# Final weighted combine of the two expert outputs, split across the scalar, vector and GpSimd engines

A Trainium2 kernel in raw Bass, reviewed for correctness before it was run.

## The reference

~~~python
import numpy as np
import jax
import jax.numpy as jnp
def _softmax(x, axis=-1):
    return jax.nn.softmax(x, axis=axis)
def _gelu(x):
    return jax.nn.gelu(x, approximate=True)
def _silu(x):
    return jax.nn.silu(x)
def _sigmoid(x):
    return jax.nn.sigmoid(x)
def _layernorm(x, axis=-1, eps=1e-05):
    m = jnp.mean(x, axis=axis, keepdims=True)
    v = jnp.var(x, axis=axis, keepdims=True)
    return (x - m) / jnp.sqrt(v + eps)
def _scatter_add(tgt, idx, src, axis=0):
    return tgt.at[idx].add(src)
def _segment_sum(src, seg, n):
    return jax.ops.segment_sum(src, seg, n)
kernel_name = 'mk_vit_tower_d1_tok_img768_r4_a4e7ed'
def setup_inputs(seed: int=0):
    np.random.seed(seed)
    _w = jnp.asarray
    def _rec_inputs():
        import jax
        import jax.numpy as jnp
        _rk = jax.random.key(seed)
        x = -0.000596345 + 1.00056 * jax.random.normal(jax.random.fold_in(_rk, 1), (16, 3, 64, 64), jnp.float32)
        return x
    x = _rec_inputs()
    def _L0_tok_setup():
        import jax, jax.numpy as jnp
        import numpy as np
        B = 16
        IMG = 64
        CH = 3
        EMBED = 64
        GP = 16
        PRE = [1, 2, 4]
        N_LEVELS = 3
        FUSED = EMBED * N_LEVELS
        def hilbert_flat_indices(n):
            t = np.arange(n * n, dtype=np.int64)
            x = np.zeros(n * n, dtype=np.int64)
            y = np.zeros(n * n, dtype=np.int64)
            s = 1
            while s < n:
                rx = 1 & t // 2
                ry = 1 & (t ^ rx)
                swap = ry == 0
                flip = swap & (rx == 1)
                x = np.where(flip, s - 1 - x, x)
                y = np.where(flip, s - 1 - y, y)
                x2 = np.where(swap, y, x)
                y2 = np.where(swap, x, y)
                x, y = (x2, y2)
                x = x + s * rx
                y = y + s * ry
                t = t // 4
                s *= 2
            return y * n + x
        def _level(x, idx, W, b, p, gp):
            Bsz, C, H, _ = x.shape
            h = H // p
            t = x.reshape(Bsz, C, h, p, h, p).transpose(0, 2, 4, 3, 5, 1).reshape(Bsz, h * h, p * p * C)
            t = t[:, idx]
            t = t.reshape(Bsz, h * h // gp, gp * p * p * C)
            return t @ W.T + b
        def _interp_linear(x, n_out):
            L = x.shape[1]
            pos = (jnp.arange(n_out, dtype=jnp.float32) + 0.5) * (L / n_out) - 0.5
            pos = jnp.clip(pos, 0.0, L - 1)
            i0 = jnp.floor(pos).astype(jnp.int32)
            i1 = jnp.minimum(i0 + 1, L - 1)
            w = (pos - i0).astype(x.dtype)
            return x[:, i0] * (1.0 - w)[None, :, None] + x[:, i1] * w[None, :, None]
        key = jax.random.key(seed)
        ks = jax.random.split(key, 9)
        inp = {'x': jax.random.normal(ks[0], (B, CH, IMG, IMG), jnp.float32)}
        for i, p in enumerate(PRE):
            din = CH * p * p * GP
            inp[f'W{i}'] = jax.random.normal(ks[1 + 2 * i], (EMBED, din), jnp.float32) * din ** (-0.5)
            inp[f'b{i}'] = jax.random.normal(ks[2 + 2 * i], (EMBED,), jnp.float32) * 0.02
        inp['Wf'] = jax.random.normal(ks[7], (FUSED, FUSED), jnp.float32) * FUSED ** (-0.5)
        inp['bf'] = jax.random.normal(ks[8], (FUSED,), jnp.float32) * 0.02
        for i, p in enumerate(PRE):
            inp[f'idx{i}'] = jnp.asarray(hilbert_flat_indices(IMG // p), jnp.int32)
        return inp
    _L0_tok_all = _L0_tok_setup()
    _L0_tok_in = {k: v for k, v in _L0_tok_all.items() if k in ('W0', 'b0', 'W1', 'b1', 'W2', 'b2', 'Wf', 'bf', 'idx0', 'idx1', 'idx2')}
    del _L0_tok_all
    def _L0_attn_setup():
        import jax, jax.numpy as jnp
        import numpy as np
        EMBED = 192
        HEADS = 12
        HEAD_DIM = EMBED // HEADS
        LN_EPS = 1e-05
        key = jax.random.key(seed)
        k1, k2, k3 = jax.random.split(key, 3)
        B, T = (2, 1024)
        x = jax.random.normal(k1, (B, T, EMBED), dtype=jnp.float32)
        w_qkv = jax.random.normal(k2, (EMBED, 3 * EMBED), dtype=jnp.float32) * EMBED ** (-0.5)
        w_out = jax.random.normal(k3, (EMBED, EMBED), dtype=jnp.float32) * EMBED ** (-0.5)
        b_out = jnp.zeros((EMBED,), dtype=jnp.float32)
        ln_g = jnp.ones((EMBED,), dtype=jnp.float32)
        ln_b = jnp.zeros((EMBED,), dtype=jnp.float32)
        return {'x': x, 'w_qkv': w_qkv, 'w_out': w_out, 'b_out': b_out, 'ln_g': ln_g, 'ln_b': ln_b}
    _L0_attn_all = _L0_attn_setup()
    _L0_attn_in = {k: v for k, v in _L0_attn_all.items() if k in ('w_qkv', 'w_out', 'b_out', 'ln_g', 'ln_b')}
    del _L0_attn_all
    def _L0_ffn_setup():
        import jax, jax.numpy as jnp
        import numpy as np
        D_MODEL = 192
        N_EXPERTS = 16
        TOP_K = 2
        D_FF = 4 * D_MODEL
        B, L = (4, 512)
        key = jax.random.key(seed)
        ks = jax.random.split(key, 6)
        s_in = 1.0 / np.sqrt(D_MODEL)
        s_ff = 1.0 / np.sqrt(D_FF)
        x = jax.random.normal(ks[0], (B, L, D_MODEL), dtype=jnp.float32)
        Wr = jax.random.uniform(ks[1], (N_EXPERTS, D_MODEL), jnp.float32, -s_in, s_in)
        W1 = jax.random.uniform(ks[2], (N_EXPERTS, D_MODEL, D_FF), jnp.float32, -s_in, s_in)
        b1 = jax.random.uniform(ks[3], (N_EXPERTS, D_FF), jnp.float32, -s_in, s_in)
        W2 = jax.random.uniform(ks[4], (N_EXPERTS, D_FF, D_MODEL), jnp.float32, -s_ff, s_ff)
        b2 = jax.random.uniform(ks[5], (N_EXPERTS, D_MODEL), jnp.float32, -s_ff, s_ff)
        return {'x': x, 'Wr': Wr, 'W1': W1, 'b1': b1, 'W2': W2, 'b2': b2}
    _L0_ffn_all = _L0_ffn_setup()
    _L0_ffn_in = {k: v for k, v in _L0_ffn_all.items() if k in ('Wr', 'W1', 'b1', 'W2', 'b2')}
    del _L0_ffn_all
    return {'x': x, 'L0_tok_W0': _L0_tok_in['W0'], 'L0_tok_b0': _L0_tok_in['b0'], 'L0_tok_W1': _L0_tok_in['W1'], 'L0_tok_b1': _L0_tok_in['b1'], 'L0_tok_W2': _L0_tok_in['W2'], 'L0_tok_b2': _L0_tok_in['b2'], 'L0_tok_Wf': _L0_tok_in['Wf'], 'L0_tok_bf': _L0_tok_in['bf'], 'L0_tok_idx0': _L0_tok_in['idx0'], 'L0_tok_idx1': _L0_tok_in['idx1'], 'L0_tok_idx2': _L0_tok_in['idx2'], 'L0_attn_w_qkv': _L0_attn_in['w_qkv'], 'L0_attn_w_out': _L0_attn_in['w_out'], 'L0_attn_b_out': _L0_attn_in['b_out'], 'L0_attn_ln_g': _L0_attn_in['ln_g'], 'L0_attn_ln_b': _L0_attn_in['ln_b'], 'L0_ffn_Wr': _L0_ffn_in['Wr'], 'L0_ffn_W1': _L0_ffn_in['W1'], 'L0_ffn_b1': _L0_ffn_in['b1'], 'L0_ffn_W2': _L0_ffn_in['W2'], 'L0_ffn_b2': _L0_ffn_in['b2']}
def reference(x, L0_tok_W0, L0_tok_b0, L0_tok_W1, L0_tok_b1, L0_tok_W2, L0_tok_b2, L0_tok_Wf, L0_tok_bf, L0_tok_idx0, L0_tok_idx1, L0_tok_idx2, L0_attn_w_qkv, L0_attn_w_out, L0_attn_b_out, L0_attn_ln_g, L0_attn_ln_b, L0_ffn_Wr, L0_ffn_W1, L0_ffn_b1, L0_ffn_W2, L0_ffn_b2):
    import jax
    import jax.numpy as jnp
    def _L0_tok_ref(x, W0, b0, W1, b1, W2, b2, Wf, bf, idx0, idx1, idx2):
        import jax, jax.numpy as jnp
        import numpy as np
        B = 16
        IMG = 64
        CH = 3
        EMBED = 64
        GP = 16
        PRE = [1, 2, 4]
        N_LEVELS = 3
        FUSED = EMBED * N_LEVELS
        def hilbert_flat_indices(n):
            t = np.arange(n * n, dtype=np.int64)
            x = np.zeros(n * n, dtype=np.int64)
            y = np.zeros(n * n, dtype=np.int64)
            s = 1
            while s < n:
                rx = 1 & t // 2
                ry = 1 & (t ^ rx)
                swap = ry == 0
                flip = swap & (rx == 1)
                x = np.where(flip, s - 1 - x, x)
                y = np.where(flip, s - 1 - y, y)
                x2 = np.where(swap, y, x)
                y2 = np.where(swap, x, y)
                x, y = (x2, y2)
                x = x + s * rx
                y = y + s * ry
                t = t // 4
                s *= 2
            return y * n + x
        def _level(x, idx, W, b, p, gp):
            Bsz, C, H, _ = x.shape
            h = H // p
            t = x.reshape(Bsz, C, h, p, h, p).transpose(0, 2, 4, 3, 5, 1).reshape(Bsz, h * h, p * p * C)
            t = t[:, idx]
            t = t.reshape(Bsz, h * h // gp, gp * p * p * C)
            return t @ W.T + b
        def _interp_linear(x, n_out):
            L = x.shape[1]
            pos = (jnp.arange(n_out, dtype=jnp.float32) + 0.5) * (L / n_out) - 0.5
            pos = jnp.clip(pos, 0.0, L - 1)
            i0 = jnp.floor(pos).astype(jnp.int32)
            i1 = jnp.minimum(i0 + 1, L - 1)
            w = (pos - i0).astype(x.dtype)
            return x[:, i0] * (1.0 - w)[None, :, None] + x[:, i1] * w[None, :, None]
        Ws = [(idx0, W0, b0, PRE[0]), (idx1, W1, b1, PRE[1]), (idx2, W2, b2, PRE[2])]
        outs = [_level(x, idx, W, b, p, GP) for idx, W, b, p in Ws]
        n_tokens = outs[0].shape[1]
        outs = [outs[0]] + [_interp_linear(o, n_tokens) for o in outs[1:]]
        y = jnp.concatenate(outs, axis=-1)
        return y @ Wf.T + bf
    def _L0_attn_ref(x, w_qkv, w_out, b_out, ln_g, ln_b):
        import jax, jax.numpy as jnp
        import numpy as np
        EMBED = 192
        HEADS = 12
        HEAD_DIM = EMBED // HEADS
        LN_EPS = 1e-05
        B, T, E = x.shape
        qkv = jnp.einsum('bte,ef->btf', x, w_qkv)
        q, k, v = jnp.split(qkv, 3, axis=-1)
        def split_heads(t):
            return t.reshape(B, T, HEADS, HEAD_DIM).transpose(0, 2, 1, 3)
        q, k, v = map(split_heads, (q, k, v))
        scores = jnp.einsum('bhtd,bhsd->bhts', q, k) / jnp.sqrt(jnp.float32(HEAD_DIM))
        attn = jax.nn.softmax(scores, axis=-1)
        out = jnp.einsum('bhts,bhsd->bhtd', attn, v)
        out = out.transpose(0, 2, 1, 3).reshape(B, T, E)
        y = jnp.einsum('bte,ef->btf', out, w_out) + b_out
        mu = jnp.mean(y, axis=-1, keepdims=True)
        var = jnp.var(y, axis=-1, keepdims=True)
        y = (y - mu) * jax.lax.rsqrt(var + LN_EPS) * ln_g + ln_b
        return y
    def _L0_ffn_ref(x, Wr, W1, b1, W2, b2):
        import jax, jax.numpy as jnp
        import numpy as np
        D_MODEL = 192
        N_EXPERTS = 16
        TOP_K = 2
        D_FF = 4 * D_MODEL
        B, L = (4, 512)
        logits = jnp.einsum('bld,ed->ble', x, Wr)
        probs = jax.nn.softmax(logits, axis=-1)
        top_p, top_idx = jax.lax.top_k(probs, TOP_K)
        gating = jnp.sum(jax.nn.one_hot(top_idx, N_EXPERTS, dtype=probs.dtype) * top_p[..., None], axis=-2)
        gate_e = jnp.moveaxis(gating, -1, 0)
        def step(y, params):
            W1e, b1e, W2e, b2e, ge = params
            h = jax.nn.gelu(jnp.einsum('bld,df->blf', x, W1e) + b1e, approximate=False)
            out = jnp.einsum('blf,fd->bld', h, W2e) + b2e
            return (y + ge[..., None] * out, None)
        y0 = jnp.zeros_like(x)
        y, _ = jax.lax.scan(step, y0, (W1, b1, W2, b2, gate_e))
        return x + y
    h = _L0_tok_ref(x, L0_tok_W0, L0_tok_b0, L0_tok_W1, L0_tok_b1, L0_tok_W2, L0_tok_b2, L0_tok_Wf, L0_tok_bf, L0_tok_idx0, L0_tok_idx1, L0_tok_idx2)
    h = h + _L0_attn_ref(_layernorm(h, axis=-1), L0_attn_w_qkv, L0_attn_w_out, L0_attn_b_out, L0_attn_ln_g, L0_attn_ln_b)
    h = h + _L0_ffn_ref(_layernorm(h, axis=-1), L0_ffn_Wr, L0_ffn_W1, L0_ffn_b1, L0_ffn_W2, L0_ffn_b2)
    return h
_drawn_inputs = setup_inputs
def setup_inputs(seed=0):
    import zlib
    import numpy as np
    out = dict(_drawn_inputs(seed))
    spreads = {'L0_attn_b_out': (0.0, 0.1), 'L0_attn_ln_g': (1.0, 0.2), 'L0_attn_ln_b': (0.0, 0.1)}
    factors = {'L0_ffn_Wr': 3.468,
     'L0_ffn_W1': 3.513,
     'L0_ffn_b1': 8.0,
     'L0_ffn_W2': 3.254,
     'L0_ffn_b2': 8.0}
    for name, (base, spread) in spreads.items():
        noise = np.random.default_rng([zlib.crc32(name.encode()), seed]).standard_normal(out[name].shape)
        drawn = base * np.exp(spread * noise) if base else spread * noise
        out[name] = jnp.asarray(drawn.astype(out[name].dtype))
    for name, factor in factors.items():
        out[name] = (out[name] * factor).astype(out[name].dtype)
    return out
~~~

## The kernel before

This version passed the check below.

Parts that the change does not touch are left out, as marked.

~~~python
import concourse.bass as bass
from concourse import mybir
from contextlib import ExitStack
def vit_tower(nc, x0, x1, x2, w0t, w1t, w2t, b012, wft, bf, idx0, idx1, idx2, w_qkv, w_out, b_out, ln_g, ln_b,
              wrt, ew1, eb1, ew2, eb2, c_ident, c_tri, c_interp1, c_interp2, c_iota, out):
    fp32, bf16, i32 = mybir.dt.float32, mybir.dt.bfloat16, mybir.dt.int32
    ALU, ACT, AX = mybir.AluOpType, mybir.ActivationFunctionType, mybir.AxisListType
    ds = bass.ds
    P = 128
    B, T, E = out.shape
    TT = T // P
    NT = B * TT
    GP = 16
    C0, C1, C2 = (a.shape[1] // B for a in (x0, x1, x2))
    T1, T2 = idx1.shape[0] // GP, idx2.shape[0] // GP
    EM = w0t.shape[1]
    KH = E // 2
    HD, HEADS = 16, E // 16
    U, HU = 4, HEADS // 4
    HH = HEADS // 2
    NPART = 3
    QPART, KPART = (0, 1, 2, 0, 1, 0), (0, 0, 0, 1, 1, 2)
    KS = len(QPART) * HD
    KM = KS + NPART
    NX1, NX2 = GP * C1 // KH, GP * C2 // KH
    NE, _, FF = ew1.shape
    FC = FF // P
    TOPK = 2
    PAIRS = TOPK * NT
    NTILE = PAIRS + NE - 1
    CG = 8
    EPS = 1e-5
    SCALE = 1.0 / HD ** 0.5
    x2_d = nc.dram_tensor("x2_rows", ((NT + 1) * P, 2 * P), fp32).ap()
    g1_d = nc.dram_tensor("level1_patches", (idx1.shape[0], x1.shape[1]), fp32).ap()
    g2_d = nc.dram_tensor("level2_patches", (idx2.shape[0], x2.shape[1]), fp32).ap()
    qk_d = nc.dram_tensor("qk_parts", (2, 2, NPART, E, T), bf16).ap()
    KR, HC = E - P, FC // 2
    NTOK, FIRST = NT * P, NT * P + P
    pair_d = nc.dram_tensor("pair_rows", (FIRST + NTOK + NTILE * P, E), fp32).ap()
    ctx = ExitStack()
    with ctx:
        def sb(name, shape, dt=fp32):
            return ctx.enter_context(nc.sbuf_tensor(name, shape, dt))
        def ps(name, shape):
            return ctx.enter_context(nc.psum_tensor(name, shape, fp32))
        def sem(name):
            return ctx.enter_context(nc.semaphore(name))
# ... lines 49 to 191 left out
        w1c = [late([P, FF // 2]) for p in range(2)]
        w2b = [late([P, FC, E]) for p in range(2)]
        b2b = [late([P, E]) for p in range(2)]
        NB = 4
        xt = [late([P, 2 * P]) for b in range(NB)]
        r_df = late([P, NTILE])
        r_of = late([P, NTILE])
        t_src = late([P, NTILE], i32)
        t_dst = late([P, NTILE], i32)
        xtT = [late([P, 2, P]) for p in range(2)]
        hT = [late([P, FF]) for p in range(2)]
        ysum = [late([P, E]) for b in range(NB)]
        CT, NC = 4, NT // 4
        pair1 = carve(shared, n_shared)([P, NT, E])
        BK = ps("BK", [P, 8, 512])
        S, ST, M0, M1 = BK[:, 0:HU, :], BK[:, HU:2 * HU, :], BK[:, 6, :], BK[:, 7, :]
        H = [[BK[:, 2 * p + c // HC, c % HC * P:(c % HC + 1) * P] for c in range(FC)] for p in range(2)]
        XT = [BK[:, 4 + p, :] for p in range(2)]
        Y = [BK[:, 6 + p, 0:E] for p in range(2)]
        names = ("ld_const ld_idx0 ld_idx1 ld_idx2 ga0 ga1 ga2 ld_w dve_init pool_init ld_pad pool_xs "
                 "pe_xT pe_o12 pe_y pe_h pe_x1T pe_q pe_k pe_v pe_s pe_nmT pe_st pe_pv "
                 "pe_oT pe_onT pe_yat pe_x2T pe_lg act_xT act_o12 act_y act_x1T act_q act_k act_nmT act_exp "
                 "act_oT act_onT act_x2T dve_max pool_nmp pool_nm dve_on dve_rden dve_h dve_st1 dve_mv1 dve_x1 dve_q dve_k pool_q3 pool_k3 act_q2 act_k2 act_v "
                 "dve_yb dve_st2 dve_mv2 dve_yn dve_st3 dve_mv3 dve_x2 dve_lg pool_rs1 pool_rs2 pool_rs3 "
                 "ld_xs20 ld_xs21 st_g2 st_g1 ld_g1 st_qk0 st_qk1 ld_qk0 ld_qk1 ld_mx0 ld_mx1 pool_var1 pool_var2 pool_var3 pool_ln pool_h2 pool_r "
                 "r_dve r_ls r_exp r_cnt pe_rank pe_tot r_id r_tab r_meta oh_hi oh_lo oh_id oh_pe st_x2 "
                 "m_x0 m_x1 m_x2 m_x3 m_wa0 m_wa1 m_wb0 m_wb1 m_b0 m_b1 m_tr m_xT m_s1 m_gelu m_s2 m_y "
                 "m_sc0 m_sc1 m_sc2 m_sc3 ld_p0 ld_p1 ld_p2 ld_p3 ld_p4 ld_p5 ld_p6 ld_p7 c_first c_out "
                 "out_done ld_b1 pe_b1 dve_b1 r_hot").split()
        s = {n: sem(n) for n in names}
        N_QK = 16 * (NPART + len(KPART))
        n_const = 16 * 16
        block = ctx.enter_context(nc.Block())
        def over_images(eng, step):
            step(-2, 0, True, False, False, False, False)
            step(-1, 1, True, True, False, False, False)
            step(0, 0, True, True, True, False, False)
            step(1, 1, True, True, True, True, False)
            step(2, 0, True, True, True, True, True)
            with eng.Fori(1, B // 2 - 2) as k:
                step(2 * k + 1, 1, True, True, True, True, True)
                step(2 * k + 2, 0, True, True, True, True, True)
            step(B - 3, (B - 3) % 2, True, True, True, True, True)
            step(B - 2, (B - 2) % 2, False, True, True, True, True)
            step(B - 1, (B - 1) % 2, False, False, True, True, True)
            step(B, B % 2, False, False, False, True, True)
            step(B + 1, (B + 1) % 2, False, False, False, False, True)
        def apart(eng):
            eng.wait_ge(s["ld_const"], n_const)
        def more(n):
            return not isinstance(n, int) or n + 1 < B
        def half(i, p):
            return (i - p) // 2
        def wait_prev(eng, which, count):
            if not (isinstance(count, int) and count <= 0):
# ... lines 247 to 249 left out
        def moe_loads(sp):
# ... lines 251 to 257 left out
            def first(t, p):
                e, new = expert(t), fresh(t)
                wait_prev(sp, s["m_s1"], t - 1)
                rows = ew1[ds(e, 1), :, :].rearrange("a k f -> (a k) f")
                sp.dma_start(w1a[p][:, :], rows[0:P, :], cond=new).then_inc(s[f"m_wa{p}"], 16)
                for h in range(2):
                    sp.dma_start(w1c[p][h * KR:(h + 1) * KR, :], rows[P:E, h * (FF // 2):(h + 1) * (FF // 2)], cond=new) \
                        .then_inc(s[f"m_wa{p}"], 16)
            def second(t, p):
                e, new = expert(t), fresh(t)
                wait_prev(sp, s["m_s2"], t - 1)
                sp.dma_start(w2b[p][:, :, :], ew2[ds(e, 1), :, :].rearrange("a (c p) d -> p (a c) d", p=P),
                             cond=new) \
                    .then_inc(s[f"m_wb{p}"], 16)
                wait_prev(sp, s["m_y"], t - 1)
                sp.dma_start(b2b[p][:, :], eb2[ds(e, 1), :].rearrange("a d -> (a d)").partition_broadcast(P),
                             cond=new) \
                    .then_inc(s[f"m_b{p}"], 16)
            first(0, 0)
            for t in range(2):
                first(t + 1, (t + 1) % 2)
                second(t, t % 2)
            with sp.Fori(0, (NTILE - 3) // 4) as k:
                for j in range(4):
                    first(4 * k + j + 3, (j + 1) % 2)
                    second(4 * k + j + 2, j % 2)
            second(NTILE - 1, (NTILE - 1) % 2)
            for b in range(NB):
                sp.wait_ge(s[f"m_sc{b}"], 16 * ((NTILE - b + NB - 1) // NB))
            for c in range(NC):
                at = slice(c * CT, (c + 1) * CT)
                for dst, row in ((xrow, 0), (pair1, FIRST)):
                    sp.dma_start(dst[:, at, :], pair_d[row:row + NTOK, :].rearrange("(p t) e -> p t e", t=NT)[:, at, :]) \
                        .then_inc(s[f"ld_p{c}"], 16)
            for c in range(NC):
                sp.wait_ge(s["c_out"], c + 1)
                sp.dma_start(out.rearrange("b (t p) e -> p (b t) e", p=P)[:, c * CT:(c + 1) * CT, :],
                             hr[:, c * CT:(c + 1) * CT, :]).then_inc(s["out_done"], 16)
            sp.wait_ge(s["out_done"], 16 * NC)
        def moe_tensor(pe):
            pe.wait_ge(s["r_cnt"], 1)
            f = r_cnt[:, :, :].rearrange("p t e -> p (t e)")
            nc.tensor.matmul(M0, tri16[:, :], f, start=True, stop=True).then_inc(s["pe_rank"], 1)
            nc.tensor.matmul(M1, ones16[:, :], f, start=True, stop=True).then_inc(s["pe_tot"], 1)
            for c in range(PAIRS // CG):
                pe.wait_ge(s["oh_lo"], c + 1)
                pe.wait_ge(s["oh_id"], c + 1)
                for g in range(CG):
                    last = nc.tensor.matmul(BK[:, 0, 0:NTILE], oh_lo[c % 2][:, g, :], oh_v[c % 2][:, g, :],
                                            start=(c == 0 and g == 0), stop=(c == PAIRS // CG - 1 and g == CG - 1))
                last.then_inc(s["oh_pe"], 1)
            pe.wait_ge(s["ld_b1"], 16)
            pe.wait_ge(s["r_hot"], 1)
            for c in range(FC):
                last = nc.tensor.matmul(BK[:, 1, c * NTILE:(c + 1) * NTILE], b1r[:, c * P:(c + 1) * P], b1e[:, :],
                                        start=True, stop=True)
            last.then_inc(s["pe_b1"], 1)
            pe.wait_ge(s["r_meta"], 1)
            pe.wait_ge(s["dve_b1"], 1)
            def rows_T(q, r):
                t, p = 4 * q + r, r % 2
                pe.wait_ge(s[f"m_x{r}"], 16 * q + 16)
                wait_prev(pe, s["m_xT"], t - 1)
                for c in range(2):
# ... lines 322 to 324 left out
            def up(q, r):
# ... lines 326 to 332 left out
                for c in range(HC):
                    for h in range(2):
                        k = slice(h * KR, (h + 1) * KR)
                        last = nc.tensor.matmul(H[p][h * HC + c], w1c[p][k, c * P:(c + 1) * P], xtT[p][k, 1, :],
                                                start=False, stop=True, skip_group_check=True)
# ... lines 338 to 345 left out
                                            start=(c == 0), stop=(c == FC - 1))
                last.then_inc(s["m_s2"], 1)
            rows_T(0, 0)
            rows_T(0, 1)
            up(0, 0)
            up(0, 1)
            rows_T(0, 2)
            down(0, 0)
            with pe.Fori(0, (NTILE - 3) // 4) as k:
                for j in range(4):
                    up(*tile_at(k, j + 2))
                    rows_T(*tile_at(k, j + 3))
                    down(*tile_at(k, j + 1))
            up(*tile_at(0, NTILE - 1))
            down(*tile_at(0, NTILE - 2))
            down(*tile_at(0, NTILE - 1))
        def moe_scalar(act):
            act.wait_ge(s["r_ls"], 1)
            nc.scalar.activation(r_p[:, :, :], r_ls[:, :, :], ACT.Exp).then_inc(s["r_exp"], 1)
            act.wait_ge(s["dve_b1"], 1)
            for t in range(NTILE):
                p = t % 2
                act.wait_ge(s["m_s1"], t + 1)
                wait_prev(act, s["m_s2"], t - 1)
                for c in range(FC):
                    last = nc.scalar.activation(hT[p][:, c * P:(c + 1) * P], H[p][c], ACT.Gelu, bias=b1t[:, c, t:t + 1])
                last.then_inc(s["m_gelu"], 1)
        def moe_vector(dve):
            done = [0]
            def then(ins):
                done[0] += 1
                ins.then_inc(s["r_dve"], 1)
                dve.wait_ge(s["r_dve"], done[0])
            def over_e(a):
                return a.unsqueeze(2).to_broadcast([P, NT, NE])
            V = nc.vector
            dve.wait_ge(s["dve_lg"], B)
            then(V.tensor_reduce(r_mx[:, :], lg[:, :, :], AX.X, ALU.max))
            V.tensor_tensor(r_ls[:, :, :], lg[:, :, :], over_e(r_mx[:, :]), ALU.subtract).then_inc(s["r_ls"], 1)
            dve.wait_ge(s["r_exp"], 1)
            then(V.tensor_reduce(r_sum[:, :], r_p[:, :, :], AX.X, ALU.add))
            then(V.reciprocal(r_mx[:, :], r_sum[:, :]))
            then(V.tensor_tensor(r_p[:, :, :], r_p[:, :, :], over_e(r_mx[:, :]), ALU.mult))
            for k in range(TOPK):
                then(V.tensor_reduce(r_gate[k][:, :], r_p[:, :, :], AX.X, ALU.max))
                then(V.tensor_tensor(r_eq[:, :, :], r_p[:, :, :], over_e(r_gate[k][:, :]), ALU.is_equal))
                then(V.scalar_tensor_tensor(r_key[:, :, :], r_eq[:, :, :], -float(NE),
                                            iota[:, 0:NE].unsqueeze(1).to_broadcast([P, NT, NE]), ALU.mult, ALU.add))
                then(V.tensor_reduce(r_km[:, :], r_key[:, :, :], AX.X, ALU.min))
                then(V.tensor_tensor(r_hot[k][:, :, :], r_key[:, :, :], over_e(r_km[:, :]), ALU.is_equal))
                if k == 0:
                    then(V.scalar_tensor_tensor(r_p[:, :, :], r_hot[0][:, :, :], -2.0, r_p[:, :, :],
                                                ALU.mult, ALU.add))
            V.tensor_tensor(r_cnt[:, :, :], r_hot[0][:, :, :], r_hot[1][:, :, :], ALU.add).then_inc(s["r_cnt"], 1)
            V.tensor_copy(r_pad[:, :], padid_i[:, :])
            V.tensor_copy(eid[:, :], eid_i[:, :])
            V.tensor_copy(r_id[:, 0, :], tokid_i[:, :])
            then(V.tensor_scalar(r_id[:, 1, :], tokid_i[:, :], float(FIRST), None, ALU.add))
            dve.wait_ge(s["pe_tot"], 1)
            tot = M1.rearrange("p (t e) -> p t e", e=NE)
            then(V.tensor_copy(r_ta[0][:, :, :], tot))
            a, b, sh = 0, 1, 1
            while sh < NT:
                V.tensor_copy(r_ta[b][:, 0:sh, :], r_ta[a][:, 0:sh, :])
                then(V.tensor_tensor(r_ta[b][:, sh:NT, :], r_ta[a][:, sh:NT, :], r_ta[a][:, 0:NT - sh, :], ALU.add))
                a, b, sh = b, a, 2 * sh
            then(V.tensor_scalar(r_ci[:, :], r_ta[a][:, NT - 1, :], float(P - 1), None, ALU.add))
            then(V.tensor_scalar(r_ti[:, :], r_ci[:, :], P.bit_length() - 1, None, ALU.arith_shift_right))
            then(V.tensor_copy(r_tn[:, :], r_ti[:, :]))
            then(V.tensor_copy(r_te[0][:, :], r_tn[:, :]))
            c, d, sh = 0, 1, 1
            while sh < NE:
                V.tensor_copy(r_te[d][:, 0:sh], r_te[c][:, 0:sh])
                then(V.tensor_tensor(r_te[d][:, sh:NE], r_te[c][:, sh:NE], r_te[c][:, 0:NE - sh], ALU.add))
                c, d, sh = d, c, 2 * sh
            ends = r_te[c]
            then(V.tensor_tensor(r_base[:, :], ends[:, :], r_tn[:, :], ALU.subtract))
            then(V.scalar_tensor_tensor(r_sl[:, :, :], r_base[:, :].unsqueeze(1).to_broadcast([P, NT, NE]), float(P),
                                        r_ta[a][:, :, :], ALU.mult, ALU.add))
            then(V.tensor_tensor(r_sl[:, :, :], r_sl[:, :, :], tot, ALU.subtract))
            dve.wait_ge(s["pe_rank"], 1)
# ... lines 427 to 435 left out
            for c in range(PAIRS // CG):
                b, at = c % 2, slice(c * CG, (c + 1) * CG)
                if c == 2:
                    then(V.tensor_tensor(r_tt[:, :, :], ends[:, :].unsqueeze(1).to_broadcast([P, NTILE, NE]),
                                         iota[:, 0:NTILE].unsqueeze(2).to_broadcast([P, NTILE, NE]), ALU.is_le))
                    then(V.tensor_reduce(r_tf[:, :], r_tt[:, :, :], AX.X, ALU.add))
                    then(V.tensor_scalar(r_tf[:, :], r_tf[:, :], float(NE - 1), None, ALU.min))
                    V.tensor_tensor(r_new[:, 2:NTILE], r_tf[:, 2:NTILE], r_tf[:, 0:NTILE - 2], ALU.not_equal)
# ... lines 444 to 447 left out
                V.tensor_tensor(oh_hi[b][:, :, :], iota[:, 0:NTILE].unsqueeze(1).to_broadcast([P, CG, NTILE]),
                                hi[:, at].unsqueeze(2).to_broadcast([P, CG, NTILE]), ALU.is_equal) \
                    .then_inc(s["oh_hi"], 1)
                if c >= 2:
                    dve.wait_ge(s["oh_pe"], c - 1)
                V.tensor_tensor(oh_lo[b][:, :, :], iota[:, :].unsqueeze(1).to_broadcast([P, CG, P]),
                                lo[:, at].unsqueeze(2).to_broadcast([P, CG, P]), ALU.is_equal) \
                    .then_inc(s["oh_lo"], 1)
            dve.wait_ge(s["oh_pe"], PAIRS // CG)
            then(V.tensor_scalar(r_emp[:, :], BK[:, 0, 0:NTILE], 0.0, None, ALU.is_equal))
            then(V.tensor_tensor(r_emp[:, :], r_emp[:, :], r_pad[:, :], ALU.mult))
            then(V.scalar_tensor_tensor(r_df[:, :], BK[:, 0, 0:NTILE], -1.0, r_emp[:, :], ALU.add, ALU.add))
            then(V.tensor_scalar(r_of[:, :], r_df[:, :], float(FIRST), float(FIRST), ALU.is_ge, ALU.mult))
            then(V.tensor_tensor(r_of[:, :], r_df[:, :], r_of[:, :], ALU.subtract))
            V.tensor_scalar(t_src[:, :], r_of[:, :], float(NTOK), None, ALU.min).then_inc(s["r_meta"], 1)
            V.tensor_copy(t_dst[:, :], r_df[:, :]).then_inc(s["r_meta"], 1)
            dve.wait_ge(s["pe_b1"], 1)
            V.tensor_copy(b1t[:, :, :], BK[:, 1, 0:FC * NTILE].rearrange("p (c t) -> p c t", t=NTILE)) \
                .then_inc(s["dve_b1"], 1)
            def rows_T(q, r):
                t, p = 4 * q + r, r % 2
                dve.wait_ge(s["m_tr"], t + 1)
                wait_prev(dve, s["m_s1"], t - 1)
                V.tensor_copy(xtT[p][:, :, :], XT[p][:, 0:2 * P].rearrange("p (c t) -> p c t", c=2)) \
                    .then_inc(s["m_xT"], 1)
            def biased(q, r):
                t, p = 4 * q + r, r % 2
                dve.wait_ge(s["m_s2"], t + 1)
                dve.wait_ge(s[f"m_b{p}"], 32 * q + 16 * (r // 2) + 16)
                wait_prev(dve, s[f"m_sc{r}"], 16 * q)
                V.tensor_tensor(ysum[r][:, :], Y[p], b2b[p][:, :], ALU.add).then_inc(s["m_y"], 1)
            for t in range(3):
                rows_T(0, t)
            for t in range(4):
                biased(0, t)
                rows_T(*tile_at(0, t + 3))
            with dve.Fori(1, (NTILE - 3) // 4) as k:
                for j in range(4):
                    biased(k, j)
                    rows_T(*tile_at(k, j + 3))
            for t in range(NTILE - 3, NTILE):
                biased(*tile_at(0, t))
            for c in range(NC):
                dve.wait_ge(s[f"ld_p{c}"], 32)
                for k, rows in ((0, xrow), (1, pair1)):
                    for t in range(c * CT, (c + 1) * CT):
                        last = V.scalar_tensor_tensor(hr[:, t, :], rows[:, t, :], r_gate[k][:, t:t + 1], hr[:, t, :],
                                                      ALU.mult, ALU.add)
                    last.then_inc(s["c_out" if k else "c_first"], 1)
                    if k == 0:
                        dve.wait_ge(s["c_first"], c + 1)
        def moe_gpsimd(pool):
            tok = r_id[:, :, :].rearrange("p k t -> p (k t)")
            for c in range(PAIRS // CG):
                pool.wait_ge(s["oh_hi"], c + 1)
                if c >= 2:
                    pool.wait_ge(s["oh_pe"], c - 1)
                nc.gpsimd.tensor_tensor(oh_v[c % 2][:, :, :], oh_hi[c % 2][:, :, :],
                                        tok[:, c * CG:(c + 1) * CG].unsqueeze(2).to_broadcast([P, CG, NTILE]),
                                        ALU.mult).then_inc(s["oh_id"], 1)
            pool.wait_ge(s["r_meta"], 2)
            pool.wait_ge(s["ld_pad"], 16)
            pool.wait_ge(s["st_x2"], 32)
            def rows(t):
                if t >= NB:
                    pool.wait_ge(s["m_tr"], t - NB + 1)
                nc.gpsimd.indirect_dma_start(xt[t % NB][:, :], None, x2_d,
                                             bass.IndirectOffsetOnAxis(t_src[:, t:t + 1], 0)) \
                    .then_inc(s[f"m_x{t % NB}"], 16)
            def place(t):
                pool.wait_ge(s["m_y"], t + 1)
                nc.gpsimd.indirect_dma_start(pair_d, bass.IndirectOffsetOnAxis(t_dst[:, t:t + 1], 0),
                                             ysum[t % NB][:, :], None).then_inc(s[f"m_sc{t % NB}"], 16)
            for t in range(NB):
                rows(t)
            for t in range(NTILE):
                if t + NB < NTILE:
                    rows(t + NB)
                place(t)
        @block.sync
        def _(sp):
            sp.dma_start(i0[:, :, :], idx0.rearrange("(c p g) -> p c g", c=TT, g=GP)).then_inc(s["ld_idx0"], 16)
            sp.dma_start(i2[:, :], idx2.rearrange("(p c) -> p c", p=P)).then_inc(s["ld_idx2"], 16)
            sp.dma_start(i1[:, :], idx1.rearrange("(p c) -> p c", p=P)).then_inc(s["ld_idx1"], 16)
            consts = [
                (ident[:, :], c_ident), (tri[:, :], c_tri), (iota[:, :], c_iota),
                (w1s[:, :, :], w1t.rearrange("(c p) e -> p c e", p=KH)),
                (w2s[:, :, :], w2t.rearrange("(c p) e -> p c e", p=KH)),
                (bias01[:, :], b012[0:P, :]), (bias2[:, :], b012[P:P + EM, :]),
                (wfa[:, :], wft[0:P, :]), (wfb[0:EM, :], wft[P:E, :]), (wfb[EM:EM + 1, :], bf),
                (wqkv[:, :, :], w_qkv.rearrange("(c p) n -> p c n", p=KH)),
                (wo[:, :, :], w_out.rearrange("(c p) n -> p c n", p=KH)),
                (wr[:, :, :], wrt.rearrange("(c p) n -> p c n", p=KH)),
                (bout_b[:, :], b_out.partition_broadcast(P)), (lng_b[:, :], ln_g.partition_broadcast(P)),
                (lnb_b[:, :], ln_b.partition_broadcast(P)),
            ]
            for dst, src in consts:
                sp.dma_start(dst, src).then_inc(s["ld_const"], 16)
            sp.dma_start(b1r[:, :], eb1).then_inc(s["ld_b1"], 16)
            sp.wait_ge(s["dve_init"], 1)
            for dst, src in ((bd[0:GP * C0, 0:EM], w0t), (rr[P - T1:P, :], c_interp1), (rr2[0:T2, :], c_interp2)):
                sp.dma_start(dst, src).then_inc(s["ld_w"], 16)
            sp.wait_ge(s["pool_init"], 4)
            sp.dma_start(x2_d[NT * P:NT * P + P, :], padrow[:, :]).then_inc(s["ld_pad"], 16)
            def a_mx(i, p, v):
                sp.wait_ge(s["act_nmT"], 2 * i + v + 1)
                sp.dma_start(qs[p][KS:KM, v * HH:(v + 1) * HH, :], nmT[:, v, :]).then_inc(s[f"ld_mx{v}"], 16)
            def st_qk(n, p, which):
                apart(sp)
                sp.wait_ge(s["pool_k3" if which else "pool_q3"], n + 1)
                sp.dma_start(qk_d[p, which].rearrange("b (c r) t -> r b c t", r=KH), qk[:, which, :, :, :]) \
                    .then_inc(s[f"st_qk{p}"], 16)
            def ld_qk(p, m, which):
                sp.wait_ge(s[f"st_qk{p}"], 32 * m + 16 * which + 16)
                src = qk_d[p, which]
                if which:
                    for at, part in enumerate(KPART):
                        sp.dma_start(ks[p][at * HD:(at + 1) * HD, :, :],
                                     src[part].rearrange("(d h) t -> d h t", d=HD)).then_inc(s[f"ld_qk{p}"], 16)
                    return
                at = 0
                for nq in range(NPART, 0, -1):
                    sp.dma_start(qs[p][at * HD:(at + nq) * HD, :, :],
                                 src[0:nq].rearrange("b (d h) t -> b d h t", d=HD)).then_inc(s[f"ld_qk{p}"], 16)
                    at += nq
            def f_xs2(n, p):
                wait_prev(sp, s["pe_xT"], n - 1)
# ... lines 575 to 603 left out
            rows = x2_d[0:NTOK, :].rearrange("(p t) e -> p t e", t=NT)
            sp.dma_start(rows[:, :, 0:E], xrow[:, :, :]).then_inc(s["st_x2"], 16)
            sp.dma_start(rows[:, :, E:2 * P], xrow[:, :, P:E]).then_inc(s["st_x2"], 16)
            moe_loads(sp)
        @block.tensor
        def _(pe):
# ... lines 610 to 745 left out
            def step(i, p, ta, tb, att, clo, fin):
# ... lines 747 to 784 left out
                if att:
                    pe.wait_ge(s["dve_yb"], j + 1) if clo else pe.wait_ge(s["act_nmT"], 2 * i + 1)
                    a_nmT(i, 1)
                    a_st(i, p, 1)
# ... lines 789 to 815 left out
                if att:
                    a_st(i, p, 3)
                    pe.wait_ge(s["dve_lg"], j2 + 1) if fin else pe.wait_ge(s["act_oT"], U * i + 2)
                    a_pv(i, p, 2)
            over_images(pe, step)
            moe_tensor(pe)
        @block.scalar
        def _(act):
            act.wait_ge(s["ld_const"], n_const)
            def f_xT(n):
                act.wait_ge(s["pe_xT"], n + 1)
                wait_prev(act, s["pe_y"], n)
                nc.scalar.activation(rr[0:GP * C0, :], M0[0:GP * C0, 0:T], ACT.Copy)
                nc.scalar.activation(x12T[:, :], M0[0:KH, T:2 * T], ACT.Copy).then_inc(s["act_xT"], 1)
            def f_o12(n):
                act.wait_ge(s["pe_o12"], n + 1)
                nc.scalar.activation(bd[P - T1:P, EM:2 * EM], M0[P - T1:P, 0:EM], ACT.Copy)
                nc.scalar.activation(bd2[0:T2, :], M0[0:T2, EM:2 * EM], ACT.Copy) \
                    .then_inc(s["act_o12"], 1)
            def f_y(n):
                act.wait_ge(s["pe_y"], n + 1)
                wait_prev(act, s["pe_h"], n)
                nc.scalar.activation(y01[:, :], M0[:, 0:T], ACT.Identity, bias=bias01[:, :])
                nc.scalar.activation(y2[0:EM, :], M0[0:EM, T:2 * T], ACT.Identity, bias=bias2[:, :]) \
                    .then_inc(s["act_y"], 1)
            def f_x1T(n):
                act.wait_ge(s["pe_x1T"], n + 1)
                wait_prev(act, s["pe_v"], n)
                nc.scalar.activation(x1T[:, :, :].rearrange("p c t -> p (c t)"), M0[0:KH, :], ACT.Copy) \
                    .then_inc(s["act_x1T"], 1)
            def f_qk(n, p, which, scale, ready, done):
                act.wait_ge(ready, n + 1)
                if which == 0:
                    wait_prev(act, s[f"st_qk{1 - p}"], 32 * half(n + 1, 1 - p))
                nc.scalar.activation(qk[:, which, 0, :, :].rearrange("p h t -> p (h t)"), M0[0:KH, :], ACT.Copy,
                                     scale=scale).then_inc(done, 1)
            def f_qk2(n, which, ready, done):
                act.wait_ge(ready, n + 1)
                nc.scalar.activation(qk[:, which, 1, :, :].rearrange("p h t -> p (h t)"), qkr[which][:, :], ACT.Copy) \
                    .then_inc(done, 1)
            def f_v(n, p):
                act.wait_ge(s["pe_v"], n + 1)
                wait_prev(act, s["pe_pv"], U * (n - 1))
                nc.scalar.activation(v[p][:, :, :, 0:HD],
                                     M0[:, 0:TT * E].rearrange("p (t h d) -> p t h d", t=TT, d=HD), ACT.Copy) \
                    .then_inc(s["act_v"], 1)
            def a_nmT(i, v):
                act.wait_ge(s["pe_nmT"], 2 * i + v + 1)
                nc.scalar.activation(nmT[:, v, :], M1[0:NPART * HH, 0:T], ACT.Copy).then_inc(s["act_nmT"], 1)
            def a_exp(i, u):
                act.wait_ge(s["pe_st"], U * i + u + 1)
                wait_prev(act, s["pe_pv"], U * i + u - 1)
                nc.scalar.activation(pT[u % 2][:, :, :], ST[:, :, :], ACT.Exp).then_inc(s["act_exp"], 1)
            def a_oT(i, u):
                act.wait_ge(s["pe_pv"], U * i + u + 1)
                if u == 0:
                    wait_prev(act, s["pe_oT"], TT * i)
                nc.scalar.activation(oT[:, u, :], M1[0:HU * 32, 0:T], ACT.Copy).then_inc(s["act_oT"], 1)
            def b_onT(j):
                act.wait_ge(s["pe_onT"], j + 1)
                wait_prev(act, s["pe_yat"], j)
                nc.scalar.activation(onT[:, :], M1[0:KH, :], ACT.Copy).then_inc(s["act_onT"], 1)
            def b_x2T(j):
                act.wait_ge(s["pe_x2T"], j + 1)
                wait_prev(act, s["pe_lg"], j)
                nc.scalar.activation(x2T[:, :], M1[0:KH, :], ACT.Copy).then_inc(s["act_x2T"], 1)
            def step(i, p, ta, tb, att, clo, fin):
                n2, n, j, j2 = i + 2, i + 1, i - 1, i - 2
# ... lines 884 to 923 left out
        def _(dve):
# ... lines 925 to 962 left out
            def f_x1(n):
                dve.wait_ge(s["pool_rs1"], n + 1)
                wait_prev(dve, s["pe_x1T"], n)
                normalize(lambda t: xn1[:, t, :], lambda t: hr[:, ds(TT * n + t, 1), :].rearrange("p a e -> p (a e)"),
                          mv1, rs1).then_inc(s["dve_x1"], 1)
            def f_qk(n, which, scale, ready, done):
                dve.wait_ge(ready, n + 1)
                nc.vector.scalar_tensor_tensor(qkr[which][:, :], M0[0:KH, :], scale,
                                               qk[:, which, 0, :, :].rearrange("p h t -> p (h t)"),
                                               ALU.mult, ALU.subtract).then_inc(done, 1)
            def a_max(i, u):
                dve.wait_ge(s["pe_s"], U * i + u + 1)
# ... lines 975 to 1057 left out
        def _(pool):
            nc.gpsimd.memset(mhalf[:, :], -0.5)
            nc.gpsimd.memset(epsc[:, :], EPS)
            nc.gpsimd.memset(padrow[:, :], 0.0).then_inc(s["pool_init"], 1)
            pool.wait_ge(s["pool_init"], 1)
            nc.gpsimd.iota(eid_i[:, :], [[1, 1]], base=0, channel_multiplier=1).then_inc(s["pool_init"], 1)
            nc.gpsimd.iota(padid_i[:, :], [[P, NTILE]], base=FIRST + NTOK + 1, channel_multiplier=1) \
                .then_inc(s["pool_init"], 1)
            nc.gpsimd.iota(tokid_i[:, :], [[1, NT]], base=1, channel_multiplier=NT).then_inc(s["pool_init"], 1)
            pool.wait_ge(s["ld_idx2"], 16)
            for c in range(T2 * GP // P):
# ... lines 1069 to 1089 left out
            def rsqrt(rs, mv, var, ready, free, added, done, n):
                pool.wait_ge(ready, n + 1)
                wait_prev(pool, free, n)
                nc.gpsimd.tensor_tensor(var[:, :], mv[:, :, 1], epsc[:, :], ALU.add).then_inc(added, 1)
                pool.wait_ge(added, n + 1)
                nc.gpsimd.tensor_tensor(rs[:, :], var[:, :], mhalf[:, :], ALU.pow).then_inc(done, 1)
            def f_qk3(n, which, ready, done):
                pool.wait_ge(ready, n + 1)
# ... lines 1098 to 1100 left out
            def a_nm(i, v):
# ... lines 1102 to 1104 left out
                one = ones[:, 0:TT * HH].rearrange("p (t h) -> p t h", t=TT)
                nc.gpsimd.tensor_tensor(nm[:, v, :, 0, :], m, one, ALU.mult).then_inc(s["pool_nmp"], 1)
                pool.wait_ge(s["pool_nmp"], at + 1)
                nc.gpsimd.tensor_tensor(rest, m, nm[:, v, :, 0, :], ALU.subtract).then_inc(s["pool_nmp"], 1)
                pool.wait_ge(s["pool_nmp"], at + 2)
                nc.gpsimd.tensor_tensor(nm[:, v, :, 1, :], rest, one, ALU.mult).then_inc(s["pool_nmp"], 1)
                pool.wait_ge(s["pool_nmp"], at + 3)
                nc.gpsimd.tensor_tensor(nm[:, v, :, 2, :], rest, nm[:, v, :, 1, :], ALU.subtract) \
                    .then_inc(s["pool_nm"], 1)
            def step(i, p, ta, tb, att, clo, fin):
# ... lines 1115 to 1123 left out
                if clo:
# ... lines 1125 to 1127 left out
                    nc.gpsimd.tensor_tensor(yg[:, :, :], yn[:, :, :], lng_b[:, :].unsqueeze(1).to_broadcast([P, TT, E]),
                                            ALU.mult).then_inc(s["pool_ln"], 1)
                    pool.wait_ge(s["pool_ln"], 2 * j + 1)
                    nc.gpsimd.tensor_tensor(yl[:, :, :], yg[:, :, :], lnb_b[:, :].unsqueeze(1).to_broadcast([P, TT, E]),
                                            ALU.add).then_inc(s["pool_ln"], 1)
                    pool.wait_ge(s["pool_ln"], 2 * j + 2)
                    nc.gpsimd.tensor_tensor(hj, hj, yl[:, :, :], ALU.add).then_inc(s["pool_h2"], 1)
                    apart(pool)
                    pool.wait_ge(s["pool_h2"], j + 1)
                if fin:
                    hj2 = hr[:, ds(TT * j2, TT), :]
                    pool.wait_ge(s["dve_x2"], j2 + 1)
                    nc.gpsimd.tensor_copy(xrow[:, ds(TT * j2, TT), :], x2c[:, :, :])
                    nc.gpsimd.tensor_tensor(hj2, hj2, x2c[:, :, :], ALU.add).then_inc(s["pool_r"], 1)
                if ta:
                    rsqrt(rs1, mv1, var1, s["dve_mv1"], s["dve_x1"], s["pool_var1"], s["pool_rs1"], n2)
# ... lines 1144 to 1161 left out
def kernel(**inputs):
# ... lines 1163 to 1168 left out
    B, C, H, _ = x.shape
    T, P = 256, 128
# ... lines 1171 to 1177 left out
    arrays = {
# ... lines 1179 to 1189 left out
        "c_iota": np.tile(np.arange(P, dtype=np.float32), (P, 1)),
# ... lines 1191 to 1193 left out
    args = [nc.dram_tensor(n, v.shape, mybir.dt.from_np(v.dtype), kind="ExternalInput").ap()
            for n, v in arrays.items()]
    args.append(nc.dram_tensor("out", (B, T, 192), mybir.dt.float32, kind="ExternalOutput").ap())
# ... lines 1197 to 1200 left out
~~~

## The change

The last stage adds each token's two gated expert rows to the residual in `hr`. Formerly the vector engine did both multiply-adds alone. Now the scalar engine multiplies the second row by its gate in place in `pair1`, while the vector engine folds the first row, its gate and the residual into `xrow`. The closing add goes to GpSimd for three tiles of each four-tile chunk and to the vector engine for the fourth, so the three engines overlap behind the loads and the output stores.

~~~diff
--- before.py
+++ after.py
@@ -215,9 +215,9 @@
                  "dve_yb dve_st2 dve_mv2 dve_yn dve_st3 dve_mv3 dve_x2 dve_lg pool_rs1 pool_rs2 pool_rs3 "
                  "ld_xs20 ld_xs21 st_g2 st_g1 ld_g1 st_qk0 st_qk1 ld_qk0 ld_qk1 ld_mx0 ld_mx1 pool_var1 pool_var2 pool_var3 pool_ln pool_h2 pool_r "
                  "r_dve r_ls r_exp r_cnt pe_rank pe_tot r_id r_tab r_meta oh_hi oh_lo oh_id oh_pe st_x2 "
                  "m_x0 m_x1 m_x2 m_x3 m_wa0 m_wa1 m_wb0 m_wb1 m_b0 m_b1 m_tr m_xT m_s1 m_gelu m_s2 m_y "
-                 "m_sc0 m_sc1 m_sc2 m_sc3 ld_p0 ld_p1 ld_p2 ld_p3 ld_p4 ld_p5 ld_p6 ld_p7 c_first c_out "
+                 "m_sc0 m_sc1 m_sc2 m_sc3 ld_p0 ld_p1 ld_p2 ld_p3 ld_p4 ld_p5 ld_p6 ld_p7 c_first c_second c_out c_pool "
                  "out_done ld_b1 pe_b1 dve_b1 r_hot").split()
         s = {n: sem(n) for n in names}
         N_QK = 16 * (NPART + len(KPART))
         n_const = 16 * 16
@@ -290,8 +290,9 @@
                     sp.dma_start(dst[:, at, :], pair_d[row:row + NTOK, :].rearrange("(p t) e -> p t e", t=NT)[:, at, :]) \
                         .then_inc(s[f"ld_p{c}"], 16)
             for c in range(NC):
                 sp.wait_ge(s["c_out"], c + 1)
+                sp.wait_ge(s["c_pool"], c + 1)
                 sp.dma_start(out.rearrange("b (t p) e -> p (b t) e", p=P)[:, c * CT:(c + 1) * CT, :],
                              hr[:, c * CT:(c + 1) * CT, :]).then_inc(s["out_done"], 16)
             sp.wait_ge(s["out_done"], 16 * NC)
         def moe_tensor(pe):
@@ -369,8 +370,13 @@
                 wait_prev(act, s["m_s2"], t - 1)
                 for c in range(FC):
                     last = nc.scalar.activation(hT[p][:, c * P:(c + 1) * P], H[p][c], ACT.Gelu, bias=b1t[:, c, t:t + 1])
                 last.then_inc(s["m_gelu"], 1)
+            for c in range(NC):
+                act.wait_ge(s[f"ld_p{c}"], 32)
+                for t in range(c * CT, (c + 1) * CT):
+                    last = nc.scalar.activation(pair1[:, t, :], pair1[:, t, :], ACT.Copy, scale=r_gate[1][:, t:t + 1])
+                last.then_inc(s["c_second"], 1)
         def moe_vector(dve):
             done = [0]
             def then(ins):
                 done[0] += 1
@@ -488,15 +494,16 @@
             for t in range(NTILE - 3, NTILE):
                 biased(*tile_at(0, t))
             for c in range(NC):
                 dve.wait_ge(s[f"ld_p{c}"], 32)
-                for k, rows in ((0, xrow), (1, pair1)):
-                    for t in range(c * CT, (c + 1) * CT):
-                        last = V.scalar_tensor_tensor(hr[:, t, :], rows[:, t, :], r_gate[k][:, t:t + 1], hr[:, t, :],
-                                                      ALU.mult, ALU.add)
-                    last.then_inc(s["c_out" if k else "c_first"], 1)
-                    if k == 0:
-                        dve.wait_ge(s["c_first"], c + 1)
+                for t in range(c * CT, (c + 1) * CT):
+                    last = V.scalar_tensor_tensor(xrow[:, t, :], xrow[:, t, :], r_gate[0][:, t:t + 1], hr[:, t, :],
+                                                  ALU.mult, ALU.add)
+                last.then_inc(s["c_first"], 1)
+                dve.wait_ge(s["c_first"], c + 1)
+                dve.wait_ge(s["c_second"], c + 1)
+                t = (c + 1) * CT - 1
+                V.tensor_tensor(hr[:, t, :], xrow[:, t, :], pair1[:, t, :], ALU.add).then_inc(s["c_out"], 1)
         def moe_gpsimd(pool):
             tok = r_id[:, :, :].rearrange("p k t -> p (k t)")
             for c in range(PAIRS // CG):
                 pool.wait_ge(s["oh_hi"], c + 1)
@@ -523,8 +530,13 @@
             for t in range(NTILE):
                 if t + NB < NTILE:
                     rows(t + NB)
                 place(t)
+            for c in range(NC):
+                pool.wait_ge(s["c_first"], c + 1)
+                pool.wait_ge(s["c_second"], c + 1)
+                at = slice(c * CT, (c + 1) * CT - 1)
+                nc.gpsimd.tensor_tensor(hr[:, at, :], xrow[:, at, :], pair1[:, at, :], ALU.add).then_inc(s["c_pool"], 1)
         @block.sync
         def _(sp):
             sp.dma_start(i0[:, :, :], idx0.rearrange("(c p g) -> p c g", c=TT, g=GP)).then_inc(s["ld_idx0"], 16)
             sp.dma_start(i2[:, :], idx2.rearrange("(p c) -> p c", p=P)).then_inc(s["ld_idx2"], 16)
~~~

## The check

The check is the build for the chip, then a run in the instruction-level simulator with its race detector on. The run must end, and the outputs must be finite and agree with the reference within bounds. The ways it can end:

A. it passes
B. a data race: two accesses to the same memory (SBUF, PSUM or DRAM) that nothing orders, a PSUM bank conflict among them
C. a semaphore race: a wait that different increments can meet, or an increment or clear that is not ordered with a wait and can change what the wait sees
D. deadlock or hang: instructions wait on each other for ever, whether the build finds the cycle, the simulator stops, or the run times out
E. NaN or inf turns up in an output or on the way
F. wrong values: finite, but they differ from the reference by more than the check allows
G. a read of memory that was never written or still holds another tile's data, or an access out of bounds
H. the build refuses the kernel: no space, an operand or instruction that the hardware rules do not allow, or a check of the builder such as low-precision accumulation
I. the chip stops the program with an error

## The review, before the run

Real sizes: B = 16 and TT = 2, so NT = 32, CT = 4 and NC = 8. The eight semaphores `ld_p0` to `ld_p7` match NC.

**`pair1`.** SP's DMA writes each chunk. ACT then scales it in place after `act.wait_ge(s[f"ld_p{c}"], 32)`. Each `ld_p{c}` gets exactly two increments of 16, so 32 means both rows have landed. DVE and Pool read after `c_second` reaches c + 1, and ACT raises it once per chunk on the last of four activations. The engine completes in order, the same idiom as the unchanged `m_gelu`.

`pair1` is carved from `shared`, so it may lie over expert weights or routing tables. The DMA already wrote all of it before the change, after the `m_sc` waits. Those waits follow m_gelu, m_s2, m_y and the scatter. ACT's new write comes after that DMA, so no older user can still be live.

**`xrow`.** DVE now overwrites it in place, tile by tile, after the same wait for 32. Its earlier reader, the `st_x2` store, is finished: Pool waits for `st_x2` at 32 before gathering, and SP reloads `xrow` only after the scatters. Pool reads tiles 4c to 4c+2 after `c_first`. DVE reads tile 4c+3 after its own wait on `c_first`. The next chunk's DVE writes touch other tiles.

**`hr`.** DVE reads all four tiles of a chunk before `c_first` rises. Pool writes `slice(c * CT, (c + 1) * CT - 1)`, three tiles, only after that. DVE writes `t = (c + 1) * CT - 1`, the fourth. The ranges are disjoint and cover the chunk. SP stores after both `c_out` and `c_pool` reach c + 1. Each gets one increment per chunk, eight in all, so neither half of a chunk can be stored stale.

**`r_gate[1]`.** DVE writes it through `then`, which waits on `r_dve`. A later DVE instruction raises `dve_b1`, and ACT waits on `dve_b1` before its GELU loop. The new ACT read is therefore ordered. Nothing rewrites the gates; the previous version read both at this same point.

**Semaphores.** `c_first`, `c_second`, `c_out` and `c_pool` each have one producing engine and monotone waits. Several engines waiting on one semaphore is harmless, since nothing clears it. The name list grows from 133 to 135, below the 256 the Trainium skill's overview gives; what the builder reserves is not shown.

**Deadlock.** Pool reaches its new waits only after every `place(t)`, so the scatters SP waits for are already issued. SP queues all sixteen loads before its first wait on `c_out`. ACT needs only the loads. DVE needs the loads and ACT. Pool needs DVE and ACT. SP's stores need DVE and Pool. There is no cycle.

**Engine rules.** The GpSimd add has only SBUF operands, shape [128, 3, 192] fp32, the same kind of add Pool already does on `hr`. The skill's GPSIMD page warns about cross-core reads between consecutive Pool instructions; here each partition uses its own data and no Pool add reads another's output. The DVE operands are full 128-partition views, with no differing quadrants. No PSUM is touched.

**Numerics.** The result is (row0·g0 + hr) + row1·g1 in fp32, the same order of sums as before. Filled bytes come from the same loads, so no unwritten read is added.

**Least trust.** The new form is `ACT.Copy, scale=r_gate[1][:, t:t + 1]`. Earlier Copy calls here pass at most a float scale, and the pointer bias in `f_y` uses Identity. The skill's ScalarE page says scale may be a `[128,1]` per-partition pointer, and the tables page says operands do not depend on the table read. It does note special back-end handling of Copy's operands, so a build refusal is the main remaining risk. The operand is fp32, one column, 128 partitions. In-place output uses an identical access pattern, so each element is read before it is written.

Chances: A 93%, B 2%, C 0.5%, D 0.5%, E 0.5%, F 1%, G 0.5%, H 1.5%, I 0.5%.

Forecast: A

## The result

The version passed the check. It also gave the right result on a Trainium2 chip.

## An earlier try

An earlier version of this change failed with a semaphore race:

~~~text
SemaphoreRace: DVE (I-5075) increments semaphore 228:c_out from 2 to 3 and is not ordered after SP (I-990)'s wait for it >= 2, which can be met by Pool (I-6455) (incremented it to 2) and also by this update: on hardware the wait may pass after either.
~~~

From that version to this one:

~~~diff
--- before.py
+++ after.py
@@ -210,19 +210,19 @@
         Y = [BK[:, 6 + p, 0:E] for p in range(2)]
         names = ("ld_const ld_idx0 ld_idx1 ld_idx2 ga0 ga1 ga2 ld_w dve_init pool_init ld_pad pool_xs "
                  "pe_xT pe_o12 pe_y pe_h pe_x1T pe_q pe_k pe_v pe_s pe_nmT pe_st pe_pv "
                  "pe_oT pe_onT pe_yat pe_x2T pe_lg act_xT act_o12 act_y act_x1T act_q act_k act_nmT act_exp "
                  "act_oT act_onT act_x2T dve_max pool_nmp pool_nm dve_on dve_rden dve_h dve_st1 dve_mv1 dve_x1 dve_q dve_k pool_q3 pool_k3 act_q2 act_k2 act_v "
                  "dve_yb dve_st2 dve_mv2 dve_yn dve_st3 dve_mv3 dve_x2 dve_lg pool_rs1 pool_rs2 pool_rs3 "
                  "ld_xs20 ld_xs21 st_g2 st_g1 ld_g1 st_qk0 st_qk1 ld_qk0 ld_qk1 ld_mx0 ld_mx1 pool_var1 pool_var2 pool_var3 pool_ln pool_h2 pool_r "
                  "r_dve r_ls r_exp r_cnt pe_rank pe_tot r_id r_tab r_meta oh_hi oh_lo oh_id oh_pe st_x2 "
                  "m_x0 m_x1 m_x2 m_x3 m_wa0 m_wa1 m_wb0 m_wb1 m_b0 m_b1 m_tr m_xT m_s1 m_gelu m_s2 m_y "
-                 "m_sc0 m_sc1 m_sc2 m_sc3 ld_p0 ld_p1 ld_p2 ld_p3 ld_p4 ld_p5 ld_p6 ld_p7 c_first c_second c_out "
+                 "m_sc0 m_sc1 m_sc2 m_sc3 ld_p0 ld_p1 ld_p2 ld_p3 ld_p4 ld_p5 ld_p6 ld_p7 c_first c_second c_out c_pool "
                  "out_done ld_b1 pe_b1 dve_b1 r_hot").split()
         s = {n: sem(n) for n in names}
         N_QK = 16 * (NPART + len(KPART))
         n_const = 16 * 16
         block = ctx.enter_context(nc.Block())
         def over_images(eng, step):
             step(-2, 0, True, False, False, False, False)
             step(-1, 1, True, True, False, False, False)
             step(0, 0, True, True, True, False, False)
@@ -284,19 +284,20 @@
             second(NTILE - 1, (NTILE - 1) % 2)
             for b in range(NB):
                 sp.wait_ge(s[f"m_sc{b}"], 16 * ((NTILE - b + NB - 1) // NB))
             for c in range(NC):
                 at = slice(c * CT, (c + 1) * CT)
                 for dst, row in ((xrow, 0), (pair1, FIRST)):
                     sp.dma_start(dst[:, at, :], pair_d[row:row + NTOK, :].rearrange("(p t) e -> p t e", t=NT)[:, at, :]) \
                         .then_inc(s[f"ld_p{c}"], 16)
             for c in range(NC):
-                sp.wait_ge(s["c_out"], 2 * c + 2)
+                sp.wait_ge(s["c_out"], c + 1)
+                sp.wait_ge(s["c_pool"], c + 1)
                 sp.dma_start(out.rearrange("b (t p) e -> p (b t) e", p=P)[:, c * CT:(c + 1) * CT, :],
                              hr[:, c * CT:(c + 1) * CT, :]).then_inc(s["out_done"], 16)
             sp.wait_ge(s["out_done"], 16 * NC)
         def moe_tensor(pe):
             pe.wait_ge(s["r_cnt"], 1)
             f = r_cnt[:, :, :].rearrange("p t e -> p (t e)")
             nc.tensor.matmul(M0, tri16[:, :], f, start=True, stop=True).then_inc(s["pe_rank"], 1)
             nc.tensor.matmul(M1, ones16[:, :], f, start=True, stop=True).then_inc(s["pe_tot"], 1)
             for c in range(PAIRS // CG):
@@ -528,19 +529,19 @@
                 rows(t)
             for t in range(NTILE):
                 if t + NB < NTILE:
                     rows(t + NB)
                 place(t)
             for c in range(NC):
                 pool.wait_ge(s["c_first"], c + 1)
                 pool.wait_ge(s["c_second"], c + 1)
                 at = slice(c * CT, (c + 1) * CT - 1)
-                nc.gpsimd.tensor_tensor(hr[:, at, :], xrow[:, at, :], pair1[:, at, :], ALU.add).then_inc(s["c_out"], 1)
+                nc.gpsimd.tensor_tensor(hr[:, at, :], xrow[:, at, :], pair1[:, at, :], ALU.add).then_inc(s["c_pool"], 1)
         @block.sync
         def _(sp):
             sp.dma_start(i0[:, :, :], idx0.rearrange("(c p g) -> p c g", c=TT, g=GP)).then_inc(s["ld_idx0"], 16)
             sp.dma_start(i2[:, :], idx2.rearrange("(p c) -> p c", p=P)).then_inc(s["ld_idx2"], 16)
             sp.dma_start(i1[:, :], idx1.rearrange("(p c) -> p c", p=P)).then_inc(s["ld_idx1"], 16)
             consts = [
                 (ident[:, :], c_ident), (tri[:, :], c_tri), (iota[:, :], c_iota),
                 (w1s[:, :, :], w1t.rearrange("(c p) e -> p c e", p=KH)),
                 (w2s[:, :, :], w2t.rearrange("(c p) e -> p c e", p=KH)),
~~~

## Which parts matter

Each of these was run through the same check:

- the change without its part at lines 373 to 373 (from `def moe_vector(dve):`) of the kernel before: deadlocked ("DeadlockException: Deadlock detected! / simulate(): machine quiescent with 11 timeline(s) still parked — deadlock: /   core 0 I-5035: parked on SemWait { wait: SyncWait { sync_type: semaphore, id: 227, ant_name: Some("c_second"), wait_mode: sem_ge_imm, wait_value: Some(1), wait_reg: None }, receive_overhead_ns: 7 }")
- the change without its part at lines 492 to 498 (from `for k, rows in ((0, xrow), (1, pair1)):`) of the kernel before: failed with a data race ("RaceCondition: Single-core race (core 0) / READ(shared) without proper synchronization with prior op WRITE(shared) which is Activation instruction #860, but this READ is only synchronized with Activation instructions through #859. / Prior Instruction I-4083 : ACT Activation wait:S[ld_p0]>=32 out=[dt.float32@shared_set:[[17800, 128], [1, 192]]] in=[dt.float32@shared_set:[[17800, 128], [1, 192]], 0, dt.float32@r_gates_set+32:[[64, 128], [1, 1]], 0] func=ActivationFunctionType.Copy ")
- the change without its part at lines 527 to 527 (from `@block.sync`) of the kernel before: deadlocked ("DeadlockException: Deadlock detected! / simulate(): machine quiescent with 5 timeline(s) still parked — deadlock: /   core 0 I-6467: parked on SemWait { wait: SyncWait { sync_type: semaphore, id: 97, ant_name: Some("barrier_Pool_Activation_PE_DVE_SP_release"), wait_mode: sem_ge_imm, wait_value: Some(1), wait_reg: None }, receive_overhead_ns: 4 }")

## Why

**The store of each chunk.** This is the place the earlier try got wrong. In the last stage two engines now write `hr`. Pool writes `slice(c * CT, (c + 1) * CT - 1)` and DVE writes `t = (c + 1) * CT - 1`. With CT = 4 that is tiles 4c to 4c+2 and tile 4c+3: disjoint, with no gap.

SP must wait for both engines. It does so with `sp.wait_ge(s["c_out"], c + 1)` and `sp.wait_ge(s["c_pool"], c + 1)`. Only DVE raises `c_out` and only Pool raises `c_pool`, once per chunk each. A count of c + 1 can therefore mean only that this engine has finished chunks 0 to c.

The earlier try used one `c_out` for both engines and waited for `2 * c + 2`. For chunk 0 SP waited for 2. DVE can add its chunk 1 increment without Pool's chunk 0 add, because in this loop DVE waits only on the loads, `c_first` and `c_second`. Two DVE increments then also make 2, and SP could store tiles 0 to 2 while they still hold the bare residual.

In the run Pool brought the count to 2 and DVE took it to 3. The detector reported that the wait may pass "after either". Stale values were not seen; that is what the code would allow.

**`pair1`, scaled in place.** SP's two loads raise `ld_p{c}` to 32. ACT waits for that, scales four tiles and raises `c_second`. Pool and DVE wait for `c_second` at c + 1 before they read.

With the new ACT part and the old DVE loop, the check found a data race. The printed prior write is an ACT Copy with `wait:S[ld_p0]>=32`. The text does not name the reader. The old DVE loop reads `pair1` with no wait on `c_second`, while Pool has that wait, so the code points to DVE.

The same printed instruction shows the Copy accepted with a pointer scale, `r_gates_set+32`, and with output and input patterns equal.

**`xrow` and the residual.** DVE writes row0·g0 + `hr` into `xrow` and raises `c_first` on the last of four instructions. Pool's closing add overwrites `hr` only after `c_first`, so DVE has already read that chunk's residual. DVE also waits for its own `c_first` before its add. The Trainium skill's VectorE page says that consecutive Vector instructions alone do not make a read after a write safe. Dropping that wait was not run.

**No cycle.** In code order SP issues all sixteen loads before its first wait on `c_out`. ACT reaches its new loop after the GELU loop and needs only the loads. DVE needs the loads and ACT. Pool needs DVE and ACT, after its last `place(t)`. SP's stores need DVE and Pool.

Two runs show that the producers are needed:

- Without the ACT part, nothing raises `c_second`. DVE and Pool both wait for it at 1 in chunk 0, and an instruction was printed parked there.
- Without the Pool part, SP finishes its loads, passes `c_out` and waits for `c_pool` at 1, which nothing raises. The printed line shows a parked wait on the barrier that joins the engines. That SP's `c_pool` wait holds it up follows from the code, not from the text.

**Numbers.** The sum is still (row0·g0 + `hr`) + row1·g1.

**Not settled.** Not run: dropping SP's `c_pool` wait alone, or letting Pool's slice cover the fourth tile. What else lies in `shared` under `pair1` is in lines left out. No timing is shown, so whether the split saves time is open.

## On a chip

The version gave the right result on a Trainium2 chip, so for that run the result is settled there. Left open is what the split gains: the Trainium skill's SBUF page says a Vector instruction with two SBUF inputs and a GpSimd instruction that reads SBUF contend for an exclusive port pair, so the two closing adds may block one another. No timing is shown.

## The review in hindsight

The forecast was right. The deciding step is the sentence that `c_first`, `c_second`, `c_out` and `c_pool` "each have one producing engine and monotone waits". One producing engine per semaphore is the property the earlier try lacked when DVE and Pool both raised `c_out`. The review tied it to the data by counting one increment per chunk on `c_second`, `c_out` and `c_pool` and checking that the two `hr` ranges are disjoint.

It stopped short of saying why two semaphores are needed instead of one with a doubled count. Nothing in its argument depends on that.

Its check that DVE and Pool read `pair1` only after `c_second` matches the data race in the run that kept the old DVE loop. Its chain from loads to ACT to DVE to Pool to SP matches the two deadlocks when the ACT or Pool part was missing.

The least trust went to `ACT.Copy` with a pointer scale, as a possible build refusal. The doubt was fair on the code alone, since no other Copy call shown is seen to take a per-partition pointer scale. The pass closed it, and the printed race text shows the very instruction with its pointer operand.

## What to carry to other kernels

When one engine's work is split over two and a third engine waits for both, give each producer its own semaphore. A shared count with a doubled threshold can be met by the faster producer's next trip, as the semaphore race in the earlier try showed. When a buffer is newly changed in place by another engine, order every reader against that change, behind that engine's semaphore if it needs the new value and ahead of the write if it needs the old one: the run that kept the old reader ended in a data race. Check also that each new wait has its producer, since leaving out the ACT loop or the Pool loop ended in a deadlock.
